# A change to a kernel

A Trainium2 kernel in raw Bass. Each change is traced through the code before it is run; then its result is given, and at the end why.

## The inputs

From the reference program:

~~~python
kernel_name = 'mk_metaformer_d1_conv_nchw96_f94f06'
~~~

The reference program's inputs, by name, type and shape:

~~~text
x: float32 [2, 96, 256, 256]
L0_conv_norm1_w: float32 [96]
L0_conv_norm1_b: float32 [96]
L0_conv_wq: float32 [96, 64]
L0_conv_wk: float32 [96, 64]
L0_conv_wv: float32 [96, 96]
L0_conv_wproj: float32 [96, 96]
L0_conv_norm2_w: float32 [96]
L0_conv_norm2_b: float32 [96]
L0_conv_fc1_w: float32 [96, 192]
L0_conv_fc1_b: float32 [192]
L0_conv_dw_w: float32 [192, 1, 5, 5]
L0_conv_dw_b: float32 [192]
L0_conv_fc2_w: float32 [192, 96]
L0_conv_fc2_b: float32 [96]
L0_ffn_W1: float32 [384, 96]
L0_ffn_b1: float32 [384]
L0_ffn_W2: float32 [96, 384]
L0_ffn_b2: float32 [96]
~~~

## The kernel

This version passes the check below. Parts that the changes do not touch are left out, as marked.

~~~python
import concourse.bass as bass
from concourse import mybir
from contextlib import ExitStack
import numpy as np
B, C, H, W = 2, 96, 256, 256
HEADS, DQ, DV = 4, 16, 24
MLP, FFN = 192, 384
PATCH, STEP = 16, 14
NPOS = 19
LAST = NPOS - 1
PULL = LAST * STEP - (H - PATCH)
NSTRIP = B * NPOS
TOK = PATCH * W
PT = PATCH * PATCH
HP = H + 4
NCH = 16
CW = TOK // NCH
fp32, bf16, fp16, fp8 = mybir.dt.float32, mybir.dt.bfloat16, mybir.dt.float16, mybir.dt.float8e5
ALU, ACT, AX = mybir.AluOpType, mybir.ActivationFunctionType, mybir.AxisListType
def hold(eng, passed, signal, count):
    eng.wait_ge(signal, count)
    eng.sem_inc(passed, 1)
def norm_stage(nc, x, ident, stat_sel, bcast_sel, xhat, rnorm, nblk=B * H * W // TOK):
    ctx = ExitStack()
    with ctx:
        def sb(name, shape, dt=fp32):
            return ctx.enter_context(nc.sbuf_tensor(name, shape, dt))
        def sem(name):
            return ctx.enter_context(nc.semaphore(name))
        X = [sb(f"X{i}", [C, TOK]) for i in range(2)]
        XH = [sb(f"XH{i}", [C, TOK]) for i in range(2)]
        SQ = sb("SQ", [C, 4, 2 * CW])
        STD = sb("STD", [C, CW])
        VR = sb("VR", [C, CW])
        RCP = sb("RCP", [C, 2, CW])
        RES = sb("RES", [C, 2, CW])
        PART = sb("PART", [C, CW], bf16)
        RB = sb("RB", [C, CW], bf16)
        EPS = sb("EPS", [C, 2])
        SSEL = sb("SSEL", [C, NCH, C])
        MEANW = sb("MEANW", [C, C])
        BSEL32 = sb("BSEL32", [C, NCH, C])
        BSEL = sb("BSEL", [C, NCH, C], bf16)
        P = ctx.enter_context(nc.psum_tensor("P0", [128, 8, 512], fp32))
# ... lines 45 to 51 left out
        VSTEPS = 7
        BPI = H * W // TOK
        pair = lambda j: slice(j * 2 * CW, (j + 1) * 2 * CW)
# ... lines 55 to 65 left out
            def where(i):
                b = sp.snap(i // BPI)
                return b, nc.s_assert_within(sp.snap(i - b * BPI), 0, BPI - 1, **in_image)
# ... lines 69 to 92 left out
        def pipeline(eng, front, back):
            front(0, 0, None)
            with eng.Fori(0, nblk // 2 - 1) as k:
                i = eng.snap(k * 2)
                front(1, i + 1, k)
                back(0, i)
                front(0, i + 2, k + 1)
                back(1, i + 1)
            front(1, nblk - 1, nblk // 2 - 1)
            back(0, nblk - 2)
            back(1, nblk - 1)
        @block.tensor
        def _(pe):
            T = nc.tensor
            pe.wait_ge(w_loaded, 48)
            pe.wait_ge(dve_init, 1)
            def front(par, i, k):
                pe.wait_ge(x_loaded[par], 16 if k is None else k * 16 + 16)
                def mean(j):
                    T.matmul(P[0:C, j % 4, :], MEANW[:, :], X[par][:, pair(j)], start=True, stop=True).then_inc(pe_mean, 1)
                for j in range(4):
                    mean(j)
# ... lines 115 to 123 left out
            def back(par, i):
                pe.wait_ge(dve_parts, i + 1)
                for j in range(8):
                    if j >= 2:
                        pe.wait_ge(dve_xh, i * 8 + (j - 1))
                    for c in (2 * j, 2 * j + 1):
                        m = T.matmul(P[0:C, 6 + j % 2, (c % 2) * CW:(c % 2 + 1) * CW], BSEL[:, c, :], RB[:, :], start=True, stop=True)
                    m.then_inc(pe_bc, 1)
            pipeline(pe, front, back)
        @block.scalar
        def _(act):
            A = nc.scalar
            act.wait_ge(dve_init, 1)
            def front(par, i, k):
                for j in range(8):
                    act.wait_ge(dve_cen, i * 8 + (j + 1))
                    if j >= 4:
                        act.wait_ge(pe_var, i * 8 + (j - 3))
                    A.activation(SQ[:, j % 4, :], XH[par][:, pair(j)], ACT.Square).then_inc(act_sq, 1)
                act.wait_ge(pe_var, i * 8 + 8)
                A.activation(STD[:, :], P[0:C, 4 + par, 0:CW], ACT.Sqrt, bias=EPS[:, 0:1]).then_inc(act_std, 1)
                act.wait_ge(dve_step, i * VSTEPS + 3)
                A.activation(STD[:, :], VR[:, :], ACT.Sqrt, bias=EPS[:, 1:2]).then_inc(act_std, 1)
            pipeline(act, front, lambda par, i: None)
        @block.vector
        def _(dve):
            V = nc.vector
# ... lines 151 to 154 left out
            def centre(par, i):
                for j in range(8):
                    dve.wait_ge(pe_mean, i * 8 + (j + 1))
                    V.tensor_tensor(XH[par][:, pair(j)], X[par][:, pair(j)], P[0:C, j % 4, :], ALU.subtract).then_inc(dve_cen, 1)
            def chain(par, i):
                v0 = i * VSTEPS
                steps = [0]
                def small(ins):
                    steps[0] += 1
                    ins.then_inc(dve_step, 1)
                    dve.wait_ge(dve_step, v0 + steps[0])
# ... lines 166 to 181 left out
            def back(par, i):
                for j in range(8):
                    dve.wait_ge(pe_bc, i * 8 + (j + 1))
                    V.tensor_tensor(XH[par][:, pair(j)], XH[par][:, pair(j)], P[0:C, 6 + j % 2, :], ALU.mult).then_inc(dve_xh, 1)
            centre(0, 0)
            chain(0, 0)
# ... lines 188 to 202 left out
QK_STEP = {2: 0, 3: 2, 4: 4, 5: 6, 6: 8, 7: 10, 0: 15, 1: 17}
OUT_STEP = {4: 1, 5: 3, 6: 5, 7: 7, 0: 12, 1: 14, 2: 16, 3: 18}
GROUPS = ((0, 5), (5, 10), (10, 15), (15, NPOS))
GROUP_STEP = (6, 11, 16, 1)
NCK = 8
CKC = W // NCK
CK = CKC * PATCH
def attention_stage(nc, xhat, rnorm, n1w, n1b, wq, wk, wv, wproj, ident, share, qrows, sums, x2map, nstrip=NSTRIP):
    ctx = ExitStack()
    with ctx:
        def sb(name, shape, dt=fp32):
            return ctx.enter_context(nc.sbuf_tensor(name, shape, dt))
        def sem(name):
            return ctx.enter_context(nc.semaphore(name))
        XH = sb("XHS", [C, 2, PATCH, W])
        RN = sb("RNS", [C, PATCH, W])
        Y = sb("Y", [C + 1, W, PATCH])
        QS = sb("QS", [128, TOK])
        KS = sb("KS", [128, TOK])
        QB = sb("QB", [128, TOK], bf16)
        KB = sb("KB", [128, TOK], bf16)
        ACCO = sb("ACCO", [128, W, PATCH])
        OS = sb("OS", [128, NPOS, PT])
        RB = sb("RBC", [128, 2, 5, PT])
        RS = sb("RSC", [128, 2, 5 * 8])
        SH = sb("SH", [128, NPOS * 8])
        TOP = sb("TOP", [128, 5 * STEP * STEP])
        TOP0 = sb("TOPA", [128, 2 * STEP])
        EDGE = sb("EDGE", [128, 5 * 2 * PATCH])
        EDGE0 = sb("EDGEA", [128, STEP * PATCH])
        WQKV = sb("WQKV", [C + 1, 2 * 128])
        RAW = sb("RAW", [C, 2 * 128])
        NW = sb("NW", [C, 2])
        WP = sb("WP", [128, C])
        IDN = sb("IDN", [128, 128])
        MSK = sb("MSK", [128, 1])
        QF = sb("QF", [128, PT])
        V = sb("V", [128, 2, 2, 128])
        NM = sb("NM", [128, 2, 128])
        PROB = sb("PROB", [128, 2, 4, 2 * PT])
        P = ctx.enter_context(nc.psum_tensor("P1", [128, 8, 512], fp32))
        B_S, B_ST, B_O, B_MV, B_CK = (0, 1, 2, 0), (3, 4), 5, 6, 7
        (w_loaded, x_loaded, rn_loaded, sh_loaded, stored) = (sem(n) for n in (
            "w_loaded", "x_loaded", "rn_loaded", "sh_loaded", "stored"))
        (sums_in, recip_out, rb_loaded, sp_passed) = (sem(n) for n in ("sums_in", "recip_out", "rb_loaded", "sp_passed"))
        ks_loaded = [sem(f"ks_loaded{i}") for i in range(4)]
        (dve_init, dve_w, dve_step, dve_qf, dve_max, dve_qb, dve_kb, dve_rs, dve_rsh, dve_out) = (sem(n) for n in (
            "dve_init", "dve_w", "dve_step", "dve_qf", "dve_max", "dve_qb", "dve_kb", "dve_rs", "dve_rsh", "dve_out"))
        (pe_bias, pe_qk, pe_v, pe_s, pe_mt, pe_st, pe_pv, pe_out) = (sem(n) for n in (
            "pe_bias", "pe_qk", "pe_v", "pe_s", "pe_mt", "pe_st", "pe_pv", "pe_out"))
        (act_qs, act_exp, act_os, act_v) = (sem(n) for n in ("act_qs", "act_exp", "act_os", "act_v"))
        (pool_y, pool_step, pool_grp, pool_passed) = (sem(n) for n in ("pool_y", "pool_step", "pool_grp", "pool_passed"))
        W_LOADS = 5 + 3 + HEADS
        PADS = 32
        NWINS = nstrip * NPOS
        assert nstrip % 2 == 0
        left = lambda j: min(j * STEP, W - PATCH)
        win = lambda j, a=0, b=PT: slice(left(j) * PATCH + a, left(j) * PATCH + b)
        ck = lambda c: slice(c * CK, (c + 1) * CK)
        last_win = lambda c: max(j for j in range(NPOS) if left(j) < (c + 1) * CKC)
        first_new = lambda j: (left(j) + PATCH - 1) // CKC
        heads = lambda t, o: t[:, o:o + 128].rearrange("c (h d) -> c h d", h=HEADS)
        in_image = dict(skip_runtime_bounds_check_because="windows and strips lie in the image by their shapes")
        def counter(eng, k):
            if k is None:
                return lambda s, per, off: s * per + off
            base = {}
            def count(s, per, off):
                if per not in base:
                    base[per] = eng.snap(k * (2 * per))
                return base[per] + (s * per + off)
            return count
        def strips(eng, body):
            body(0, counter(eng, None), None, False, True)
            with eng.Fori(0, nstrip // 2 - 1) as k:
                n = counter(eng, k)
                body(1, n, k, True, True)
                body(2, n, k, True, True)
            body(nstrip - 1, counter(eng, None), None, True, False)
        block = ctx.enter_context(nc.Block())
        @block.sync
        def _(sp):
            def load(dst, src):
                sp.dma_start(dst, src).then_inc(w_loaded, 16)
# ... lines 287 to 307 left out
            def place(s, k):
                if k is None:
                    return s // NPOS, s % NPOS, min(s % NPOS * STEP, H - PATCH)
                u = sp.snap(k * 2 + s)
                b = sp.snap(u // NPOS)
                i = nc.s_assert_within(sp.snap(u - b * NPOS), 0, LAST, **in_image)
                return b, i, nc.s_assert_within(sp.snap(i * STEP - (i // LAST) * PULL), 0, H - PATCH, **in_image)
            def keys(s, n, c):
                hold(sp, sp_passed, act_qs, n(s, NCK, c + 1))
                for h in range(HEADS):
                    sp.dma_start(KS[32 * h:32 * h + DQ, ck(c)], QS[32 * h + DQ:32 * h + 2 * DQ, ck(c)]).then_inc(ks_loaded[c % 4], 16)
            def spread(s, n, q, first):
                j0, j1 = GROUPS[q]
# ... lines 321 to 328 left out
                hold(sp, sp_passed, dve_rsh, n(s, 4, q + 1))
                sp.dma_start(sums[sl, 0:HEADS * PT * nw].rearrange("(p e) -> p e", p=128), RS[:, sl, 0:8 * nw]).then_inc(recip_out, 16)
                hold(sp, sp_passed, recip_out, n(s, 64, 16 * q + 16))
                for h in range(HEADS):
                    sp.dma_start(RB[32 * h:32 * h + 32, sl, 0:nw, :].rearrange("p j t -> p (j t)"),
                                 sums[sl:sl + 1, h * PT * nw:(h + 1) * PT * nw].to_broadcast([32, PT * nw])).then_inc(rb_loaded, 16)
            def store(s, k, side):
                b, i, r = place(s, k)
                half = slice(side * (W // 2), (side + 1) * (W // 2))
                src = XH[:, s % 2, :, half]
                if k is None:
                    dst = x2rows[:, b, 2 + r:2 + r + PATCH, half]
                else:
                    dst = x2rows[:, bass.ds(b, 1), bass.ds(nc.s_assert_within(sp.snap(r + 2), 2, H - PATCH + 2, **in_image), PATCH), half]\
                        .rearrange("c a r w -> c (a r) w")
                sp.dma_start(dst, src).then_inc(stored, 16)
            def fetch(s, k, side):
                b, i, r = next_place(s, k)
                half = slice(side * (W // 2), (side + 1) * (W // 2))
                if k is None:
                    src = xhat[:, b, r * W:r * W + TOK].rearrange("c (r w) -> c r w", w=W)
                else:
                    tok = bass.ds(nc.s_assert_within(sp.snap(r * W), 0, (H - PATCH) * W, **in_image), TOK)
                    src = xhat[:, bass.ds(b, 1), tok].rearrange("c a (r w) -> (c a) r w", w=W)
                sp.dma_start(XH[:, (s + 1) % 2, :, half], src[:, :, half]).then_inc(x_loaded, 16)
            def next_place(s, k):
                return place(s + 1, k)
            def body(s, n, k, prev, follow):
                keys(s, n, 2)
                if prev:
                    spread(s - 1, n, 3, False)
                    b, i, r = place(s, k)
                    sp.dma_start(SH[:, :], share[i, :, :] if k is None else share[bass.ds(i, 1), :, :].rearrange("a p e -> (a p) e"))\
                      .then_inc(sh_loaded, 16)
                if follow:
                    b, i, r = next_place(s, k)
                    hold(sp, sp_passed, pool_y, n(s, NCK, NCK))
                    src = rnorm[b:b + 1, r * W:r * W + TOK] if k is None else \
                        rnorm[bass.ds(b, 1), bass.ds(nc.s_assert_within(sp.snap(r * W), 0, (H - PATCH) * W, **in_image), TOK)]
                    sp.dma_start(flat(RN[:, :, :]), src.to_broadcast([C, TOK])).then_inc(rn_loaded, 16)
                keys(s, n, 3)
                keys(s, n, 4)
                spread(s, n, 0, not prev)
                keys(s, n, 5)
                hold(sp, sp_passed, stored, n(s, 32, PADS - 16 if prev else PADS))
                if prev:
                    hold(sp, sp_passed, dve_out, n(s, NCK, 0))
                    store(s - 1, k, 1)
                if follow:
                    fetch(s, k, 0)
                keys(s, n, 6)
                hold(sp, sp_passed, stored, n(s, 32, PADS))
                if follow:
                    fetch(s, k, 1)
                keys(s, n, 7)
                spread(s, n, 1, not prev)
                if follow:
                    keys(s + 1, n, 0)
                spread(s, n, 2, False)
                if follow:
                    keys(s + 1, n, 1)
                hold(sp, sp_passed, dve_out, n(s, NCK, 4))
                store(s, k, 0)
# ... lines 392 to 402 left out
        def _(pool):
            G = nc.gpsimd
            def fresh_y(s, n, c, first):
                x = slice(c * CKC, (c + 1) * CKC)
                if c == 0:
                    hold(pool, pool_passed, x_loaded, n(s, 32, 32))
                    hold(pool, pool_passed, rn_loaded, n(s, 16, 16))
                if not first:
                    hold(pool, pool_passed, pe_v, n(s - 1, NPOS, last_win(c) + 1))
                G.tensor_tensor(Y[0:C, x, :], XH[:, s % 2, :, x].rearrange("c r w -> c w r"), RN[:, :, x].rearrange("c r w -> c w r"),
                                ALU.mult).then_inc(pool_y, 1)
            split = lambda t, m: t.rearrange("p (x r) -> p x r", r=m)
            o_all = OS[:, :, :].rearrange("p j (x r) -> p j x r", r=PATCH)
            r_all = [RB[:, i, :, :].rearrange("p j (x r) -> p j x r", r=PATCH) for i in range(2)]
            def group(s, n, q, kind, step, prev):
                j0, j1 = GROUPS[q]
                jm = min(j1, LAST)
# ... lines 420 to 444 left out
                def put(ins):
                    done[0] += 1
                    ins.then_inc(pool_step, 1)
                def settle():
                    hold(pool, pool_passed, pool_step, step + done[0])
# ... lines 450 to 470 left out
                return done[0]
            def body(s, n, kind, kind_before, step, prev, follow):
                if prev:
                    step += group(s - 1, n, 3, kind_before, step, s > 1)
                step += group(s, n, 0, kind, step, prev)
                step += group(s, n, 1, kind, step, prev)
                if follow:
                    for c in range(4):
                        fresh_y(s + 1, n, c, False)
                step += group(s, n, 2, kind, step, prev)
                if follow:
                    for c in range(4, NCK):
                        fresh_y(s + 1, n, c, False)
                return step
            KINDS = [0 if i == 0 else 2 if i == LAST else 1 for i in range(NPOS)]
            STEPS_MID = (2 + 6) + (1 + 6) + (1 + 3) + (1 + 3)
# ... lines 487 to 512 left out
        def _(pe):
            T = nc.tensor
            pe.wait_ge(w_loaded, 16 * W_LOADS)
            T.matmul(P[C:C + 1, B_CK, 0:2 * 128], NW[:, 1:2], RAW[:, :], start=True, stop=True).then_inc(pe_bias, 1)
            pe.wait_ge(dve_w, 1)
            yf = Y[:, :, :].rearrange("c x r -> c (x r)")
            af = ACCO[:, :, :].rearrange("p x r -> p (x r)")
            def queries_keys(s, n, c, outs):
                pe.wait_ge(pool_y, n(s, NCK, c + 1))
                if c > 0 or s > 0:
                    pe.wait_ge(act_qs, n(s, NCK, c))
                if outs is not None:
                    pe.wait_ge(dve_out, outs)
                T.matmul(P[:, B_CK, :], WQKV[:, 0:128], yf[:, ck(c)], start=True, stop=True).then_inc(pe_qk, 1)
            def project(s, n, c, kept, outs):
                pe.wait_ge(pool_grp, n(s, 4, c // 2 + 1))
                pe.wait_ge(act_qs, kept)
                if outs is not None:
                    pe.wait_ge(dve_out, outs)
                T.matmul(P[0:C, B_CK, :], WP[:, :], af[:, ck(c)], start=True, stop=True).then_inc(pe_out, 1)
            def values(j):
                for half in range(2):
                    v = T.matmul(P[:, B_MV, PT + half * 128:PT + half * 128 + 128], yf[:, win(j, half * 128, half * 128 + 128)],
                                 WQKV[:, 128:256], start=True, stop=True)
                v.then_inc(pe_v, 1)
            def scores(j, *hs):
                for half in range(2):
                    for h in hs:
                        hr = slice(32 * h, 32 * h + 32)
                        m = T.matmul(P[:, B_S[h], half * PT:(half + 1) * PT],
                                     QB[hr, win(j, half * 128, half * 128 + 128)], KB[hr, win(j)], start=True, stop=True)
                m.then_inc(pe_s, 1)
            def maxima():
                for half in range(2):
                    m = T.transpose(P[:, B_MV, half * 128:half * 128 + 128], NM[:, half, :], IDN[:, :])
                m.then_inc(pe_mt, 1)
            def scores_t(j, pair):
                for half in range(2):
                    for h in (2 * pair, 2 * pair + 1):
                        hr = slice(32 * h, 32 * h + 32)
                        m = T.matmul(P[:, B_ST[h % 2], half * PT:(half + 1) * PT],
                                     KS[hr, win(j, half * 128, half * 128 + 128)], QF[hr, :], start=True, stop=True)
                m.then_inc(pe_st, 1)
            def weigh(par):
                for half in range(2):
                    for h in range(HEADS):
                        m = T.matmul(P[32 * h:32 * h + 32, B_O, 0:PT], V[:, par, half, 32 * h:32 * h + 32],
                                     PROB[:, par, h, half * PT:(half + 1) * PT],
                                     start=(half == 0), stop=(half == 1))
                m.then_inc(pe_pv, 1)
            def body(s, n, k, prev, follow):
                kept, outs = 2, -4
                for j in range(NPOS):
                    par = (s * NPOS + j) % 2
                    more = follow or j < LAST
                    nj = (j + 1) % NPOS
                    pe.wait_ge(dve_max, n(s, 4 * NPOS, 4 * j + 4))
                    pe.wait_ge(act_v, n(s, NPOS, j + 1))
                    maxima()
                    if more:
                        pe.wait_ge(dve_kb, n(s, NCK, NCK * ((j + 1) // NPOS) + first_new(nj) + 1))
                        scores(nj, 0, 1, 2)
                    for c, at in QK_STEP.items():
                        if at == j and (c > 1 or follow):
                            queries_keys(s + (c < 2), n, c, n(s, NCK, outs) if prev or outs > 0 else None)
                            kept += 1
                    for c, at in OUT_STEP.items():
                        if at == j and (c < 4 or prev):
                            project(s - (c > 3), n, c, n(s, NCK, kept), n(s, NCK, outs) if prev or outs > 0 else None)
                            outs += 1
                        elif at == j:
                            outs += 1
                    pe.wait_ge(dve_qf, n(s, NPOS, j + 1))
                    if prev or j > 0:
                        pe.wait_ge(act_exp, n(s, 4 * NPOS, 4 * j))
                    scores_t(j, 0)
                    if more:
                        pe.wait_ge(dve_max, n(s, 4 * NPOS, 4 * j + 5))
                        scores(nj, 3)
                    if prev or j > 0:
                        if prev or j > 1:
                            pe.wait_ge(act_os, n(s, NPOS, j - 1))
                        weigh(1 - par)
                    if more:
                        values(nj)
                    pe.wait_ge(act_exp, n(s, 4 * NPOS, 4 * j + 2))
                    scores_t(j, 1)
            n0 = counter(pe, None)
            queries_keys(0, n0, 0, None)
            queries_keys(0, n0, 1, None)
            pe.wait_ge(dve_kb, 1)
            scores(0, 0, 1, 2)
            values(0)
            pe.wait_ge(dve_max, 1)
            scores(0, 3)
            strips(pe, body)
            last = nstrip - 1
            pe.wait_ge(act_exp, 4 * NWINS)
            pe.wait_ge(act_os, NWINS - 1)
            weigh((NWINS - 1) % 2)
            for c in range(4, NCK):
                project(last, n0, c, nstrip * NCK, last * NCK + c)
        @block.scalar
        def _(act):
            A = nc.scalar
            def keep_qk(s, n, c, first):
                act.wait_ge(pe_qk, n(s, NCK, c + 1))
                if not first:
                    act.wait_ge(dve_qf, n(s - 1, NPOS, last_win(c) + 1))
                A.activation(QS[:, ck(c)], P[:, B_CK, :], ACT.Copy).then_inc(act_qs, 1)
            def keep_v(s, n, j, par):
                act.wait_ge(pe_v, n(s, NPOS, j + 1))
                A.activation(V[:, par, :, :], P[:, B_MV, PT:2 * PT].rearrange("p (a c) -> p a c", a=2), ACT.Copy).then_inc(act_v, 1)
            def keep_o(s, n, j, first):
                act.wait_ge(pe_pv, n(s, NPOS, j + 1))
                starts = [g[0] for g in GROUPS]
                if j in starts and not first:
                    act.wait_ge(pool_grp, n(s - 1, 4, starts.index(j) + 1))
                A.activation(OS[:, j, :], P[:, B_O, 0:PT], ACT.Copy).then_inc(act_os, 1)
            def body(s, n, k, prev, follow):
                for j in range(NPOS):
                    par = (s * NPOS + j) % 2
                    for c, at in QK_STEP.items():
                        if at == j and (c > 1 or follow):
                            keep_qk(s + (c < 2), n, c, not prev and c > 1)
                    for u in range(4):
                        if u == 2:
                            if prev and j == 0:
                                keep_o(s - 1, n, LAST, k is None and s == 1)
                            elif j > 0:
                                keep_o(s, n, j - 1, not prev)
                            if follow or j < LAST:
                                keep_v(s, n, j + 1, 1 - par)
                        if u % 2 == 0:
                            act.wait_ge(pe_st, n(s, 2 * NPOS, 2 * j + u // 2 + 1))
                        A.activation(PROB[:, par, u, :], P[:, B_ST[u % 2], :], ACT.Exp, scale=DQ ** -0.5).then_inc(act_exp, 1)
            n0 = counter(act, None)
            keep_qk(0, n0, 0, True)
            keep_qk(0, n0, 1, True)
            keep_v(0, n0, 0, 0)
            strips(act, body)
            keep_o(nstrip - 1, n0, LAST, False)
        @block.vector
        def _(dve):
            V_ = nc.vector
            V_.memset(RAW[:, :], 0.0)
            V_.memset(WP[:, :], 0.0)
            V_.memset(ACCO[:, :, :], 0.0)
            V_.memset(KS[:, :], 1.0)
            V_.memset(Y[C:C + 1, :, :], 1.0)
            V_.memset(NM[:, :, :], 0.0).then_inc(dve_init, 1)
            dve.wait_ge(w_loaded, 16 * W_LOADS)
            V_.tensor_scalar(WQKV[0:C, :], RAW[:, :], NW[:, 0:1], None, ALU.mult)
            dve.wait_ge(pe_bias, 1)
            V_.tensor_copy(WQKV[C:C + 1, :], P[C:C + 1, B_CK, 0:2 * 128]).then_inc(dve_step, 1)
            dve.wait_ge(dve_step, 1)
            V_.memset(heads(WQKV, 128)[C:C + 1, :, DV:DV + 1], 1.0).then_inc(dve_w, 1)
            def queries16(s, n, c):
                dve.wait_ge(act_qs, n(s, NCK, c + 1))
                V_.tensor_copy(QB[:, ck(c)], QS[:, ck(c)]).then_inc(dve_qb, 1)
            def keys16(s, n, c):
                dve.wait_ge(ks_loaded[c % 4], n(s, 2 * 64, 64 * (c // 4) + 64))
                V_.tensor_scalar(KB[:, ck(c)], KS[:, ck(c)], MSK[:, 0:1], None, ALU.mult).then_inc(dve_kb, 1)
            def query_row(s, n, j):
                dve.wait_ge(pe_mt, n(s, NPOS, j + 1))
                V_.scalar_tensor_tensor(QF[:, :], QS[:, win(j)], MSK[:, 0:1], P[:, B_MV, 0:PT], ALU.mult, ALU.subtract).then_inc(dve_qf, 1)
            def row_max(s, n, j):
                for u in range(4):
                    if u in (0, 3):
                        dve.wait_ge(pe_s, n(s, 2 * NPOS, 2 * j + u // 3 + 1))
                    V_.tensor_reduce(NM[:, :, 32 * u + DQ], P[:, B_S[u], :].rearrange("p (a m) -> p a m", a=2),
                                     axis=AX.X, op=ALU.max).then_inc(dve_max, 1)
            def shares(s, n, q, first):
                j0, j1 = GROUPS[q]
                r = RS[:, q % 2, 0:8 * (j1 - j0)]
                dve.wait_ge(sums_in, n(s, 256, 64 * q + 64))
                V_.reciprocal(r, r).then_inc(dve_rs, 1)
                if q == 0 and not first:
                    dve.wait_ge(sh_loaded, n(s, 16, 0))
                dve.wait_ge(dve_rs, n(s, 4, q + 1))
                V_.tensor_tensor(r, r, SH[:, 8 * j0:8 * j1], ALU.mult).then_inc(dve_rsh, 1)
            def residual(s, n, c):
                dve.wait_ge(pe_out, n(s, NCK, c + 1))
                x = XH[:, s % 2, :, c * CKC:(c + 1) * CKC]
                V_.tensor_tensor(x, P[0:C, B_CK, :].rearrange("c (w r) -> c r w", r=PATCH), x, ALU.add).then_inc(dve_out, 1)
            def body(s, n, k, prev, follow):
                for j in range(NPOS):
                    query_row(s, n, j)
                    if follow or j < LAST:
                        row_max(s, n, j + 1)
                    for c, at in QK_STEP.items():
                        if at == j - 1 and (c > 1 or follow):
                            queries16(s + (c < 2), n, c)
                    for c, at in OUT_STEP.items():
                        if at == j and (c < 4 or prev):
                            residual(s - (c > 3), n, c)
                    for q, at in enumerate(GROUP_STEP):
                        if at == j and (q < 3 or prev):
                            shares(s - (q > 2), n, q, not prev)
                    for c, at in QK_STEP.items():
                        if c == 1 and j == 0:
                            keys16(s, n, 1)
                        elif c != 1 and at == j - 2 and (c > 1 or follow):
                            keys16(s + (c < 2), n, c)
# ... lines 717 to 726 left out
RO, RI = 10, 14
WX, WI = 5, 9
NWIN = 52
WP2 = WX * NWIN + 4
MSTRIP = 26
MPULL = MSTRIP * RO - H
NS2 = B * MSTRIP
KW, MW = RI * WI, RO * WX
TI, TO = RI * WP2, RO * W
FT = 2 * W
NF = TO // FT
XF = 43
NX = (W + XF - 1) // XF
NL = RI * W // FT
NB = (NWIN + 7) // 8
NG = NWIN // 4
GP = 8
NCG = C // (2 * GP)
def map_stage(nc, x, n2w, n2b, fc1w, fc1b, dww, dwb, fc2w, fc2b, w1, b1, w2, b2, ident, stat_sel, bcast_sel, taps, inside,
              x2map, out, nstrip=NS2):
    ctx = ExitStack()
    with ctx:
        def sb(name, shape, dt=fp32):
            return ctx.enter_context(nc.sbuf_tensor(name, shape, dt))
        def sem(name):
            return ctx.enter_context(nc.semaphore(name))
        X2 = sb("X2", [C, RI * W])
        XN = sb("XN", [C + 1, WP2, RI])
        T = sb("T", [C, 3 * TO])
        Y1 = sb("Y1", [128, MLP, NWIN])
        WC = sb("WC", [KW + 1, MLP * MW + 64 - MW])
        Z2 = sb("Z2", [128, C, NWIN])
        Z = sb("Z", [C, 2, WX * NWIN * RO])
        SQ = sb("SQ2", [C, 4, FT])
        STD = sb("STD2", [C, CW])
        STD3 = sb("STD3", [C, CW])
        RCP = sb("RCP2", [C, CW])
        RES = sb("RES2", [C, CW])
        PART = sb("PART2", [C, CW], bf16)
        RB = [sb(f"RB2{i}", [C, CW], bf16) for i in range(2)]
# ... lines 767 to 770 left out
        EPS = sb("EPSB", [C, 1])
        NW = sb("NW2", [C, 3])
        FC1 = sb("FC1", [C + 1, MLP])
        FB = sb("FB", [C + 1, MLP])
# ... lines 775 to 777 left out
        BQ = sb("BQ", [128, 4], fp8)
        BF = sb("BF", [128, 4])
        IDN = sb("IDN2", [128, 128])
        SSEL = sb("SSEL2", [C, NCH - 1 + C])
        MEANW = sb("MEANW2", [C, C])
        BSEL = sb("BSEL2", [C, NCH, C], bf16)
        P = ctx.enter_context(nc.psum_tensor("P2", [128, 8, 512], fp32))
        y1f = Y1[:, :, :].rearrange("p c w -> p (c w)")
        TAPS = y1f[0:26, 0:MW * (KW + 1)].rearrange("t (m k) -> t m k", m=MW)
        DW = y1f[0:26, 6400:6400 + MLP]
# ... lines 788 to 791 left out
        BR = y1f[0:128, 9000:9004]
        xnf = XN[:, :, :].rearrange("c w r -> c (w r)")
        xrow = lambda j: XN[0:C, 2:2 + W, 2 * j:2 * j + 2]
        CN = Z2[0:C, :, :].rearrange("p c w -> p (c w)")[:, 0:TO]
# ... lines 796 to 808 left out
        W_LOADS = 21
        VSTEPS = 5
        NZ = 6
        def zcols(k):
            return k // NZ, k % NZ * 44, min(k % NZ * 44 + 44, WX * NWIN)
        fch = lambda j: slice(j * FT, (j + 1) * FT)
        def tch(half, j):
            return bass.ds(half + j * FT, FT)
        def half_of(eng, u):
            if isinstance(u, int):
                return u % 3 * TO
            return nc.s_assert_within(eng.snap((u - (u // 3) * 3) * TO), 0, 2 * TO, **in_image)
# ... lines 821 to 825 left out
            def load(dst, src):
                sp.dma_start(dst, src).then_inc(w_loaded, 16)
# ... lines 828 to 856 left out
            def top_of(t):
                return t * RO - (t // (MSTRIP - 1)) * MPULL
            def rows_of(u, b):
                return nc.s_assert_within(sp.snap(top_of(nc.s_assert_within(sp.snap(u - b * MSTRIP), 0, MSTRIP - 1, **in_image)) * W),
                                          0, (H - RO) * W, **in_image)
            def fetch_map(u):
                b = sp.snap(u // MSTRIP)
                sp.dma_start(X2[:, :], x2map[:, bass.ds(b, 1), bass.ds(rows_of(u, b), RI * W)]
                             .rearrange("c a n -> c (a n)")).then_inc(x2_loaded, 16)
            def store(u):
                b0 = sp.snap(u // MSTRIP)
                hold(sp, sp_passed, pool_out, sp.snap(u * NF + NF + 2))
                sp.dma_start(ov[:, bass.ds(b0, 1), bass.ds(rows_of(u, b0), TO)].rearrange("c a n -> c (a n)"),
                             T[:, bass.ds(half_of(sp, u), TO)]).then_inc(stored, 16)
# ... lines 871 to 896 left out
        def _(pool):
            G = nc.gpsimd
            def begin(u):
                n = u * 16 + 16 if isinstance(u, int) else pool.snap(u * 16 + 16)
                pool.wait_ge(xo_loaded, n)
                pool.wait_ge(x2_loaded, n)
                t = T[:, bass.ds(half_of(pool, u), TO)].rearrange("c (r w) -> c r w", w=W)
                G.tensor_tensor(t, t, X2[:, 2 * W:2 * W + TO].rearrange("c (r w) -> c r w", w=W), ALU.add).then_inc(pool_x, 1)
            def end(u):
                o0 = u * NF if isinstance(u, int) else pool.snap(u * NF)
                half = half_of(pool, u)
                for j in range(NF):
                    pool.wait_ge(dve_y, o0 + (j + 1))
                    G.tensor_tensor(T[:, tch(half, j)], T[:, tch(half, j)], Y16[:, j % 2, :], ALU.add).then_inc(pool_out, 1)
# ... lines 911 to 917 left out
        def _(pe):
            M = nc.tensor
# ... lines 920 to 926 left out
            def mean2(v, j):
                if j == 0:
                    pe.wait_ge(x2_loaded, v * 16 + 16)
                if j >= 2:
                    pe.wait_ge(dve_cen, v * NL + (j - 1))
                M.matmul(P[0:C, 4 + j % 2, :], MEANW[:, :], X2[:, fch(j)], start=True, stop=True).then_inc(pe_mean, 1)
            def var2(v, j):
                pe.wait_ge(act_sq, v * NL + (j + 1))
                for c in (2 * j, 2 * j + 1):
                    m = M.matmul(P[0:C, 7, 0:CW], SSEL[:, NCH - 1 - c:NCH - 1 - c + C], SQ[:, 2 + j % 2, (c % 2) * CW:(c % 2 + 1) * CW],
                                 start=(c == 0), stop=(c == RI - 1))
                m.then_inc(pe_var, 1)
            def spread2(v, j):
                if j == 0:
                    pe.wait_ge(dve_parts2, v + 1)
                if j >= 2:
                    pe.wait_ge(dve_xn, v * NL + (j - 1))
                for c in (2 * j, 2 * j + 1):
                    m = M.matmul(P[0:C, 5 + j % 2, (c % 2) * CW:(c % 2 + 1) * CW], BSEL[:, c, :], RB[0][:, :], start=True, stop=True)
                m.then_inc(pe_bc, 1)
            def fc2(nx, j):
                if j >= 2:
                    pe.wait_ge(dve_sum, nx + (j - 1))
                px = slice(XF * j * RO, min(XF * (j + 1), W) * RO)
                for half in range(2):
                    m = M.matmul(P[0:C, j % 2, 0:px.stop - px.start], FC2[:, half, :], Z[:, half, px], start=(half == 0), stop=(half == 1))
                m.then_inc(pe_fc2, 1)
            def mean3(half3, n5, nx, j):
                if j == 0:
                    pe.wait_ge(dve_sum, nx + NX)
                if j >= 2:
                    pe.wait_ge(dve_cen3, n5 + (j - 1))
                M.matmul(P[0:C, 2 + j % 2, :], MEANW[:, :], T[:, tch(half3, j)], start=True, stop=True).then_inc(pe_mean3, 1)
            def var3(n5, j):
                pe.wait_ge(act_sq3, n5 + (j + 1))
                for c in (2 * j, 2 * j + 1):
                    m = M.matmul(P[0:C, 4, 0:CW], SSEL[:, NCH - 1 - c:NCH - 1 - c + C], SQ[:, j % 2, (c % 2) * CW:(c % 2 + 1) * CW],
                                 start=(c == 0), stop=(c == 2 * NF - 1))
                m.then_inc(pe_var3, 1)
            def spread3(n5, j):
                if j >= 1:
                    pe.wait_ge(dve_t8, n5 + j)
                for c in (2 * j, 2 * j + 1):
                    m = M.matmul(P[0:C, 4, (c % 2) * CW:(c % 2 + 1) * CW], BSEL[:, c, :], RB[1][:, :], start=True, stop=True)
                m.then_inc(pe_bc3, 1)
            def hidden(n5, j):
                hold(pe, pe_passed, dve_t8, n5 + (j + 1))
                if j >= 1:
                    hold(pe, pe_passed, act_h, n5 + j)
                for f in range(3):
                    m = M.matmul(P[:, f, :], W1Q[:, f * 128:(f + 1) * 128], T8[:, j % 2, :], start=True, stop=True)
                m.then_inc(pe_h, 1)
            def output(n5, j):
                hold(pe, pe_passed, dve_h8, n5 + (j + 1))
                if j >= 1:
                    hold(pe, pe_passed, act_y, n5 + j)
                for f in range(3):
                    m = M.matmul(P[0:C, 3, :], W2Q[:, f, :], H8[:, f, :], start=(f == 0), stop=(f == 2))
                m.then_inc(pe_y, 1)
            def windows(v, *rs):
                for r in rs:
                    if r == 0:
                        pe.wait_ge(in_loaded, v * 16 + 16)
                        pe.wait_ge(dve_xn, v * NL + NL)
                    if r >= 3:
                        pe.wait_ge(act_win, v * (2 * NG) + (r - 2))
                    for i in range(2):
                        w = 2 * r + i
                        m = M.matmul(P[0:KW, 5 + (r + 2) % 3, i * MLP:(i + 1) * MLP],
                                     xnf[:, RI * WX * w:RI * WX * w + KW], FC1[:, :], start=True, stop=True)
                    m.then_inc(pe_win, 1)
            def second_half(n1, n5, nx, half3, v):
                def beside(piece, *js):
                    if v is not None:
                        for j in js:
                            piece(v, j)
# ... lines 1003 to 1052 left out
                def beside(piece, *js):
                    if v is not None:
                        for j in js:
                            piece(v, j)
# ... lines 1057 to 1107 left out
        def _(act):
            A = nc.scalar
            act.wait_ge(dve_w, 1)
            def square2(v, j):
                act.wait_ge(dve_cen, v * NL + (j + 1))
                if j >= 2:
                    act.wait_ge(pe_var, v * NL + (j - 1))
                A.activation(SQ[:, 2 + j % 2, :], X2[:, fch(j)], ACT.Square).then_inc(act_sq, 1)
            def std2(v):
                act.wait_ge(pe_var, v * NL + NL)
                A.activation(STD[:, :], P[0:C, 7, 0:CW], ACT.Sqrt, bias=EPS[:, 0:1]).then_inc(act_std, 1)
            def square3(n5, j):
                act.wait_ge(dve_cen3, n5 + (j + 1))
                if j >= 2:
                    act.wait_ge(pe_var3, n5 + (j - 1))
                A.activation(SQ[:, j % 2, :], CN[:, fch(j)], ACT.Square).then_inc(act_sq3, 1)
            def hidden16(n5, j):
                act.wait_ge(pe_h, n5 + (j + 1))
                if j >= 1:
                    act.wait_ge(dve_h8, n5 + j)
                A.activation(H16[:, :, :], P[:, 0:3, :], ACT.Copy).then_inc(act_h, 1)
            def out16(n5, j):
                act.wait_ge(pe_y, n5 + (j + 1))
                act.wait_ge(pool_out, n5 + max(2, j + 1))
                A.activation(Y16[:, j % 2, :], P[0:C, 3, :], ACT.Copy).then_inc(act_y, 1)
            def windows(v, *rs):
                for r in rs:
                    act.wait_ge(pe_win, v * (2 * NG) + (r + 1))
                    A.activation(Y1[0:KW, :, 2 * r:2 * r + 2],
                                 P[0:KW, 5 + (r + 2) % 3, 0:2 * MLP].rearrange("p (w c) -> p c w", w=2), ACT.Gelu).then_inc(act_win, 1)
# ... lines 1138 to 1153 left out
                def beside(*rs):
                    if v is not None:
                        windows(v, *rs)
# ... lines 1157 to 1192 left out
        def _(dve):
            V = nc.vector
# ... lines 1195 to 1218 left out
                def small(ins):
                    steps[0] += 1
                    ins.then_inc(dve_step, 1)
                    fill(steps[0])
                    dve.wait_ge(dve_step, v0 + steps[0])
# ... lines 1224 to 1232 left out
            def centre2(v, j):
                if j == 0:
                    dve.wait_ge(pool_x, v + 1)
                dve.wait_ge(pe_mean, v * NL + (j + 1))
                V.tensor_tensor(X2[:, fch(j)], X2[:, fch(j)], P[0:C, 4 + j % 2, :], ALU.subtract).then_inc(dve_cen, 1)
            def scale2(v, j):
                dve.wait_ge(pe_bc, v * NL + (j + 1))
                V.tensor_tensor(xrow(j), X2[:, fch(j)].rearrange("c (r w) -> c w r", w=W),
                                P[0:C, 5 + j % 2, :].rearrange("c (r w) -> c w r", w=W), ALU.mult).then_inc(dve_xn, 1)
            def add_fc2(half3, nx, j):
                dve.wait_ge(pe_fc2, nx + (j + 1))
                x0, x1 = XF * j, min(XF * (j + 1), W)
                t = T[:, bass.ds(half3, TO)].rearrange("c (y x) -> c y x", x=W)[:, :, x0:x1]
                V.scalar_tensor_tensor(t, P[0:C, j % 2, 0:(x1 - x0) * RO].rearrange("c (x y) -> c y x", y=RO), NW[:, 2:3], t,
                                       ALU.add, ALU.add).then_inc(dve_sum, 1)
            def centre3(half3, n5, j):
                dve.wait_ge(pe_mean3, n5 + (j + 1))
                V.tensor_tensor(CN[:, fch(j)], T[:, tch(half3, j)], P[0:C, 2 + j % 2, :], ALU.subtract).then_inc(dve_cen3, 1)
            def scale3(n5, j):
                hold(dve, dve_passed, pe_bc3, n5 + (j + 1))
                if j >= 2:
                    hold(dve, dve_passed, pe_h, n5 + (j - 1))
                V.tensor_tensor(T8[:, j % 2, :], CN[:, fch(j)], P[0:C, 4, :], ALU.mult, saturate=False).then_inc(dve_t8, 1)
            def hidden8(n5, j):
                if j >= 1:
# ... lines 1258 to 1268 left out
            def out16(n5, j):
                dve.wait_ge(act_y, n5 + (j + 1))
                V.tensor_scalar(Y16[:, j % 2, :], Y16[:, j % 2, :], BF[0:C, 3:4], None, ALU.add).then_inc(dve_y, 1)
            def back(n7, *qs):
                for q in qs:
                    w0, nw = 8 * q, min(8, NWIN - 8 * q)
                    bank = 4 + 2 * (q % 2)
                    dve.wait_ge(pe_zt, n7 + (q + 1))
                    p = P[0:C, bank:bank + 2, :].rearrange("c a (w h m) -> c (a w) h m", w=4, h=2)
                    for half in range(2):
                        z = Z[:, half, MW * w0:MW * (w0 + nw)].rearrange("c (w m) -> c w m", m=MW)
                        V.tensor_tensor(z, p[:, 0:nw, half, 0:MW], z, ALU.add).then_inc(dve_z, 1)
            def first_half(n7, steps2, v):
                if v is None:
                    back(n7, *range(NB))
                    return
                for j in range(NL):
                    centre2(v, j)
                dve.wait_ge(act_std, v + 1)
                parts(STD, RB[0], CW, steps2, dve_parts2, lambda i: back(n7, i - 1))
                back(n7, 5, 6)
            def second_half(n1, n5, nx, half3, steps3, v):
                def beside(piece, *js):
                    if v is not None:
                        for j in js:
                            piece(v, j)
# ... lines 1295 to 1332 left out
def constants():
# ... lines 1334 to 1350 left out
    share = np.stack([np.concatenate([np.tile(np.concatenate(row[a:b]).reshape(32, -1), (HEADS, 1)) for a, b in GROUPS], 1)
# ... lines 1352 to 1366 left out
def kernel(**inputs):
# ... lines 1368 to 1373 left out
    t = {n: nc.dram_tensor(n, a.shape, fp32, kind="ExternalInput").ap() for n, a in arrays.items()}
# ... lines 1375 to 1377 left out
    xhat = nc.dram_tensor("xhat", (C, B, H * W), fp32, kind="Internal").ap()
    rnorm = nc.dram_tensor("rnorm", (B, H * W), fp32, kind="Internal").ap()
    sums = nc.dram_tensor("sums", (2, HEADS * 5 * PT), fp32, kind="Internal").ap()
    x2map = nc.dram_tensor("x2map", (C, B, HP * W), fp32, kind="Internal").ap()
    out = nc.dram_tensor("out", (B, C, H, W), fp32, kind="ExternalOutput").ap()
# ... lines 1383 to 1391 left out
~~~

## The check

Each version is built for the chip and then run in the instruction-level simulator with its race detector on. The run must end, and the outputs must be finite and agree with the reference within bounds. A version can fail by a data race, a semaphore race, a deadlock, NaN or inf, wrong values, a read of memory that it has not written, or a refusal by the build. The simulator fills memory that was never written with NaN and refuses most reads of bytes that still belong to an earlier tile.

## Change 1, to the kernel above

~~~diff
--- before.py
+++ after.py
@@ -241,7 +241,7 @@
         NM = sb("NM", [128, 2, 128])
         PROB = sb("PROB", [128, 2, 4, 2 * PT])
         P = ctx.enter_context(nc.psum_tensor("P1", [128, 8, 512], fp32))
-        B_S, B_ST, B_O, B_MV, B_CK = (0, 1, 2, 0), (3, 4), 5, 6, 7
+        B_ST, B_S, B_MT, B_OV, B_CK = (0, 1, 2, 3), (4, 5, 4, 5), 5, 6, 7
         (w_loaded, x_loaded, rn_loaded, sh_loaded, stored) = (sem(n) for n in (
             "w_loaded", "x_loaded", "rn_loaded", "sh_loaded", "stored"))
         (sums_in, recip_out, rb_loaded, sp_passed) = (sem(n) for n in ("sums_in", "recip_out", "rb_loaded", "sp_passed"))
@@ -532,7 +532,7 @@
                 T.matmul(P[0:C, B_CK, :], WP[:, :], af[:, ck(c)], start=True, stop=True).then_inc(pe_out, 1)
             def values(j):
                 for half in range(2):
-                    v = T.matmul(P[:, B_MV, PT + half * 128:PT + half * 128 + 128], yf[:, win(j, half * 128, half * 128 + 128)],
+                    v = T.matmul(P[:, B_OV, PT + half * 128:PT + half * 128 + 128], yf[:, win(j, half * 128, half * 128 + 128)],
                                  WQKV[:, 128:256], start=True, stop=True)
                 v.then_inc(pe_v, 1)
             def scores(j, *hs):
@@ -544,19 +544,19 @@
                 m.then_inc(pe_s, 1)
             def maxima():
                 for half in range(2):
-                    m = T.transpose(P[:, B_MV, half * 128:half * 128 + 128], NM[:, half, :], IDN[:, :])
+                    m = T.transpose(P[:, B_MT, half * 128:half * 128 + 128], NM[:, half, :], IDN[:, :])
                 m.then_inc(pe_mt, 1)
-            def scores_t(j, pair):
+            def scores_t(j):
                 for half in range(2):
-                    for h in (2 * pair, 2 * pair + 1):
+                    for h in range(HEADS):
                         hr = slice(32 * h, 32 * h + 32)
-                        m = T.matmul(P[:, B_ST[h % 2], half * PT:(half + 1) * PT],
+                        m = T.matmul(P[:, B_ST[h], half * PT:(half + 1) * PT],
                                      KS[hr, win(j, half * 128, half * 128 + 128)], QF[hr, :], start=True, stop=True)
                 m.then_inc(pe_st, 1)
             def weigh(par):
                 for half in range(2):
                     for h in range(HEADS):
-                        m = T.matmul(P[32 * h:32 * h + 32, B_O, 0:PT], V[:, par, half, 32 * h:32 * h + 32],
+                        m = T.matmul(P[32 * h:32 * h + 32, B_OV, 0:PT], V[:, par, half, 32 * h:32 * h + 32],
                                      PROB[:, par, h, half * PT:(half + 1) * PT],
                                      start=(half == 0), stop=(half == 1))
                 m.then_inc(pe_pv, 1)
@@ -567,11 +567,10 @@
                     more = follow or j < LAST
                     nj = (j + 1) % NPOS
                     pe.wait_ge(dve_max, n(s, 4 * NPOS, 4 * j + 4))
-                    pe.wait_ge(act_v, n(s, NPOS, j + 1))
                     maxima()
                     if more:
                         pe.wait_ge(dve_kb, n(s, NCK, NCK * ((j + 1) // NPOS) + first_new(nj) + 1))
-                        scores(nj, 0, 1, 2)
+                        scores(nj, 0)
                     for c, at in QK_STEP.items():
                         if at == j and (c > 1 or follow):
                             queries_keys(s + (c < 2), n, c, n(s, NCK, outs) if prev or outs > 0 else None)
@@ -583,32 +582,35 @@
                         elif at == j:
                             outs += 1
                     pe.wait_ge(dve_qf, n(s, NPOS, j + 1))
+                    if more:
+                        scores(nj, 1)
                     if prev or j > 0:
                         pe.wait_ge(act_exp, n(s, 4 * NPOS, 4 * j))
-                    scores_t(j, 0)
+                    scores_t(j)
                     if more:
-                        pe.wait_ge(dve_max, n(s, 4 * NPOS, 4 * j + 5))
-                        scores(nj, 3)
+                        pe.wait_ge(dve_max, n(s, 4 * NPOS, 4 * j + 6))
+                        scores(nj, 2, 3)
+                    pe.wait_ge(act_v, n(s, NPOS, j + 1))
+                    if prev or j > 1:
+                        pe.wait_ge(act_os, n(s, NPOS, j - 1))
                     if prev or j > 0:
-                        if prev or j > 1:
-                            pe.wait_ge(act_os, n(s, NPOS, j - 1))
                         weigh(1 - par)
                     if more:
                         values(nj)
-                    pe.wait_ge(act_exp, n(s, 4 * NPOS, 4 * j + 2))
-                    scores_t(j, 1)
             n0 = counter(pe, None)
             queries_keys(0, n0, 0, None)
             queries_keys(0, n0, 1, None)
             pe.wait_ge(dve_kb, 1)
-            scores(0, 0, 1, 2)
+            scores(0, 0)
+            scores(0, 1)
+            pe.wait_ge(dve_max, 2)
+            scores(0, 2, 3)
             values(0)
-            pe.wait_ge(dve_max, 1)
-            scores(0, 3)
             strips(pe, body)
             last = nstrip - 1
             pe.wait_ge(act_exp, 4 * NWINS)
             pe.wait_ge(act_os, NWINS - 1)
+            pe.wait_ge(act_v, NWINS)
             weigh((NWINS - 1) % 2)
             for c in range(4, NCK):
                 project(last, n0, c, nstrip * NCK, last * NCK + c)
@@ -622,30 +624,28 @@
                 A.activation(QS[:, ck(c)], P[:, B_CK, :], ACT.Copy).then_inc(act_qs, 1)
             def keep_v(s, n, j, par):
                 act.wait_ge(pe_v, n(s, NPOS, j + 1))
-                A.activation(V[:, par, :, :], P[:, B_MV, PT:2 * PT].rearrange("p (a c) -> p a c", a=2), ACT.Copy).then_inc(act_v, 1)
+                A.activation(V[:, par, :, :], P[:, B_OV, PT:2 * PT].rearrange("p (a c) -> p a c", a=2), ACT.Copy).then_inc(act_v, 1)
             def keep_o(s, n, j, first):
                 act.wait_ge(pe_pv, n(s, NPOS, j + 1))
                 starts = [g[0] for g in GROUPS]
                 if j in starts and not first:
                     act.wait_ge(pool_grp, n(s - 1, 4, starts.index(j) + 1))
-                A.activation(OS[:, j, :], P[:, B_O, 0:PT], ACT.Copy).then_inc(act_os, 1)
+                A.activation(OS[:, j, :], P[:, B_OV, 0:PT], ACT.Copy).then_inc(act_os, 1)
             def body(s, n, k, prev, follow):
                 for j in range(NPOS):
                     par = (s * NPOS + j) % 2
                     for c, at in QK_STEP.items():
                         if at == j and (c > 1 or follow):
                             keep_qk(s + (c < 2), n, c, not prev and c > 1)
+                    act.wait_ge(pe_st, n(s, NPOS, j + 1))
                     for u in range(4):
-                        if u == 2:
-                            if prev and j == 0:
-                                keep_o(s - 1, n, LAST, k is None and s == 1)
-                            elif j > 0:
-                                keep_o(s, n, j - 1, not prev)
-                            if follow or j < LAST:
-                                keep_v(s, n, j + 1, 1 - par)
-                        if u % 2 == 0:
-                            act.wait_ge(pe_st, n(s, 2 * NPOS, 2 * j + u // 2 + 1))
-                        A.activation(PROB[:, par, u, :], P[:, B_ST[u % 2], :], ACT.Exp, scale=DQ ** -0.5).then_inc(act_exp, 1)
+                        A.activation(PROB[:, par, u, :], P[:, B_ST[u], :], ACT.Exp, scale=DQ ** -0.5).then_inc(act_exp, 1)
+                    if prev and j == 0:
+                        keep_o(s - 1, n, LAST, k is None and s == 1)
+                    elif j > 0:
+                        keep_o(s, n, j - 1, not prev)
+                    if follow or j < LAST:
+                        keep_v(s, n, j + 1, 1 - par)
             n0 = counter(act, None)
             keep_qk(0, n0, 0, True)
             keep_qk(0, n0, 1, True)
@@ -675,11 +675,11 @@
                 V_.tensor_scalar(KB[:, ck(c)], KS[:, ck(c)], MSK[:, 0:1], None, ALU.mult).then_inc(dve_kb, 1)
             def query_row(s, n, j):
                 dve.wait_ge(pe_mt, n(s, NPOS, j + 1))
-                V_.scalar_tensor_tensor(QF[:, :], QS[:, win(j)], MSK[:, 0:1], P[:, B_MV, 0:PT], ALU.mult, ALU.subtract).then_inc(dve_qf, 1)
+                V_.scalar_tensor_tensor(QF[:, :], QS[:, win(j)], MSK[:, 0:1], P[:, B_MT, 0:PT], ALU.mult, ALU.subtract).then_inc(dve_qf, 1)
             def row_max(s, n, j):
                 for u in range(4):
-                    if u in (0, 3):
-                        dve.wait_ge(pe_s, n(s, 2 * NPOS, 2 * j + u // 3 + 1))
+                    if u < 3:
+                        dve.wait_ge(pe_s, n(s, 3 * NPOS, 3 * j + u + 1))
                     V_.tensor_reduce(NM[:, :, 32 * u + DQ], P[:, B_S[u], :].rearrange("p (a m) -> p a m", a=2),
                                      axis=AX.X, op=ALU.max).then_inc(dve_max, 1)
             def shares(s, n, q, first):
~~~

### Trace

1. Hunks in order.
- Bank map: `B_ST` = 0..3, `B_S` = (4,5,4,5), `B_MT` = 5, `B_OV` = 6, `B_CK` = 7.
- `values`: writes bank 6, columns 256:512.
- `maxima`: writes bank 5, columns 0:256. `scores_t`: four heads, banks 0..3, one `pe_st` increment per window. `weigh`: bank 6, columns 0:256.
- PE body: `act_v` wait moved down, `scores(nj, 0)` after `maxima()`.
- PE body: `scores(nj, 1)` after the `dve_qf` wait, `scores(nj, 2, 3)` after `dve_max >= 4j+6`; the `act_exp >= 4j+2` wait is removed; prologue split into three `scores` calls; epilogue gains `act_v >= NWINS`.
- ACT: `keep_v`, `keep_o` read bank 6; four Exp after one `pe_st` wait; `keep_o`, `keep_v` moved after them.
- DVE: `query_row` reads bank 5; `row_max` waits on `pe_s`, three per window.

2. Counts. Let g = 19s + j be the window number; `n(s, per, off)` is `s*per + off`. Each window gives 3 `pe_s`, 4 `dve_max`, 1 `pe_st`, 4 `act_exp`, and 1 each of `pe_v`, `pe_pv`, `act_v`, `act_os`. `row_max(s, n, j+1)` at j = 18 waits for 57s + 57 + u + 1, which equals 3(g+1) + u + 1. `pe_st` uses `n(s, NPOS, j+1)` = g+1. The strides agree with the increments. NWINS = 38·19 = 722.

3. Bank 4 (heads 0 and 2). `scores(nj, 0)` follows `pe.wait_ge(dve_max, 4g+4)`, so the reduce of head 2 of window g has ended. `scores(nj, 2, 3)` follows `dve_max >= 4g+6`: window g+1 supplies increments 4g+5 (head 0) and 4g+6 (head 1). g = 0: value 6; g = 100: value 406; g = 720: value 2886. Head 0's read is finished before head 2 overwrites the bank.

4. Bank 5 (heads 1, 3 and the transposed maxima). Sequence per trip: `maxima()` after `dve_max >= 4g+4` (head 3 of window g read); `query_row` after `pe_mt >= g+1`; `scores(nj, 1)` after `dve_qf >= g+1`; reduce u = 1 after `pe_s >= 3(g+1)+2`; head 3 after `dve_max >= 4g+6`; reduce u = 3. Question: u = 3 has no wait of its own. The wait at u = 2 is `pe_s >= 3(g+1)+3`, raised by the last matmul of `scores(nj, 2, 3)`. The Trainium skill, "TensorE: Matmul & The Clock Gate", states that matmuls start and end in program order, so that increment covers all four matmuls, and u = 3 is issued after that wait.

5. Row tiles sharing a bank. The Trainium skill, "PSUM — Partial Sum Buffer", warns that writes from different row tiles into one bank need synchronisation. In `scores_t` each row tile `hr` has its own bank 0..3. In `scores(nj, 2, 3)` rows 64:96 go to bank 4 and rows 96:128 to bank 5. Head 0 then head 2 on bank 4 are linked through `pe_s` and `dve_max >= 4g+6`; head 2 then the next head 0 through `dve_max >= 4g+8`. The full-height transpose and head 1 on bank 5 are linked by `pe_mt` and `dve_qf`. Every such pair has a semaphore chain between.

6. `NM` and `QF`. `row_max(g+1)` overwrites `NM`, which `maxima()` reads; it follows `query_row(g)`, which waited on `pe_mt >= g+1`. `query_row(g+1)` overwrites `QF`, which `scores_t(g)` reads. It needs `maxima(g+1)`, which needs `dve_max >= 4g+8`, which needs the third `pe_s` of window g+1, issued after `scores_t(j)`. In-order completion on PE carries it.

7. Banks 0..3. `scores_t(g)` follows `act_exp >= 4g`: all Exp reads of window g−1 are done. For g = 0 the banks have no earlier reader in this stage, since `B_S` left them. The Exp reads follow `pe_st >= g+1` and cover columns 0:512, both halves written. The removed `act_exp >= 4j+2` wait guarded reuse of banks 3 and 4 within one window, which no longer occurs.

8. Bank 6, PE against ACT. In trip g PE writes `weigh(g−1)` then `values(g+1)`. Earlier readers are `keep_v(g)` and `keep_o(g−2)`, both in ACT trip g−1; they are covered by `act_v >= g+1` and `act_os >= g−1`. Question: `keep_o(g−1)` waits only for `pe_pv >= g` and reads columns 0:256; can it overlap `values(g+1)`, writing columns 256:512 of the same bank and quadrants? PE issues `values(nj)` directly after `weigh` with no wait between. ACT trip g: four Exp after `pe_st >= g+1`, then `keep_o` with `act.wait_ge(pe_pv, n(s, NPOS, j + 1))`. Neither `pe_st` nor `pe_pv` is raised after `values(nj)`; the `pe_v` wait stands in `keep_v`, which comes after `keep_o`. First case: g = 1, `weigh` of window 0 gives `pe_pv` = 1, `values(2)` follows, and `keep_o(0, n, 0, True)` reads `P[:, 6, 0:256]` with nothing ordering it against those two matmuls. The same holds for g = 100 (`pe_pv` = 100) up to g = 720; g = 721 has no `values`. The PSUM page states that a TensorE write and a ScalarE read on one bank and quadrant collide even on disjoint columns. This pair is an unordered bank conflict. Before the change the two lived in banks 5 and 6.

9. Accumulation bits in bank 6. `weigh` half 0 starts each head in its own quadrant, half 1 accumulates; `values` with `start=True` comes after the group has closed and clears bits only, leaving the data for `keep_o`. Values are unaffected by this.

10. `V` and `PROB`. `keep_v(g+1)` overwrites slot 1−par, read by `weigh(g−1)`; it waits on `pe_v >= g+2` from `values(g+1)`, issued after that `weigh`. `weigh(g−1)` needs `act_v >= g` and `act_exp >= 4g`, both waited. Exp(g) overwrites `PROB[:, par]`, read by `weigh(g−2)` in trip g−1, before `scores_t(g)`. All closed by printed waits.

11. Deadlock. PE needs `dve_max >= 4g+6`, from DVE after `query_row(g)` and two `pe_s` already issued. `scores(nj, 0)` needs `dve_kb` as before. PE needs `act_v >= g+1`, from ACT trip g−1, which needs `values(g)` from PE trip g−1. `keep_qk` at the head of ACT trip g needs `queries_keys` early in PE trip g, whose waits do not depend on later ACT work. Prologue: `keep_v(0)` needs `values(0)`, now after `dve_max >= 2`; the DVE prologue, lines 717 to 726, is left out. Epilogue: `act_v` reaches 1 + 721 = 722 = NWINS. The printed lines form no cycle.

12. Weighing. Counts, banks 0..5 and the SBUF buffers close. The one open pair is `keep_o` reading bank 6 against `values(nj)` writing bank 6, unordered on every schedule from window g = 1. The bytes are disjoint and the Exp instructions may delay the read in time, so a pass is possible only if bank-level ordering goes unchecked. The forecast is a PSUM bank conflict reported as a data race.

Verdict before the run: it fails with a data race (chance of passing: 22 in 100).

### Result

The version failed with a data race.

~~~text
PsumBankConflict: PSUM bank conflict (core 0): Activation READ(P1) and the earlier PE WRITE(P1) both use PSUM bank 6, partitions 0-31, and nothing orders them: the earlier instruction is PE instruction #1342 and engine Activation is only synchronized with PE instructions through #1340.
Prior Instruction I-3134 :  PE Matmult out=[dt.float32@P1_set+3456:[[4096, 128], [1, 128]]] in=[dt.float32@WQKV_set+128:[[256, 97], [1, 128]], dt.float32@Y_set+576:[[4096, 97], [1, 128]]] start_tensor_calc=True stop_tensor_calc=True tile_size=(128, 128) tile_position=(0, 0)  update:S[pe_v]++1
Current Instruction I-6296 : ACT Activation wait:S[pe_pv]>=1 out=[dt.float32@OS_set:[[4864, 128], [1, 256]]] in=[dt.float32@P1_set+3072:[[4096, 128], [1, 256]], 0, 1, 0] func=ActivationFunctionType.Copy  update:S[act_os]++1
~~~

## Trying a fix

Step 8 found this fault. The Activation read is `keep_o` of window 0, waiting on `pe_pv` >= 1; PE #1342, the Matmult that raises `pe_v`, is the second matmul of `values(2)`, past #1340, in bank 6. `values` must precede `weigh`, so that `pe_pv` covers both.

~~~diff
--- before.py
+++ after.py
@@ -594,8 +594,8 @@
                     if prev or j > 1:
                         pe.wait_ge(act_os, n(s, NPOS, j - 1))
+                    if more:
+                        values(nj)
                     if prev or j > 0:
                         weigh(1 - par)
-                    if more:
-                        values(nj)
             n0 = counter(pe, None)
             queries_keys(0, n0, 0, None)
~~~

`pe_pv` now follows both writers of bank 6, and ACT issues `keep_v` after `keep_o`, so both reads, and the overwrite of `V`, come after `weigh`. The next trip's `act_v` and `act_os` waits still precede both writers. No count changes. `values` needs nothing from `weigh`, so no cycle forms, and its closed groups leave their data in place. The left-out DVE prologue and later stages remain a modest risk. Chance of passing: 87 in 100.

The patched version passed the check.

The run confirms that every bank conflict the simulator saw is gone; the patched version was not run on a chip. The patch cures the fault by real order and keeps the rest of the change. What it gives up is the overlap of `keep_o` with `values(nj)`, which was the fault itself. The cause's "`values` must precede `weigh`" is too strong: a wait on `pe_v` for `values(nj)` before the copy in `keep_o` would also order the pair.

## Why change 1 failed

The rule that decides the case comes from the Trainium skill, "PSUM — Partial Sum Buffer": two engines on one bank and quadrant collide even on disjoint columns. In the original kernel `B_O` = 5 and `B_MV` = 6 kept the pair apart.

A chip would be harmed when the accesses overlap (not run): that page reports `PSUM_COLLISION`, status 1004, and mostly wrong read data.

The trace in hindsight. Step 8 decided it, and it also noted that the `pe_v` wait stands in `keep_v`, after `keep_o`. One statement in it is too wide: `keep_o` does not wait only for `pe_pv`, since at the first window of a group, after the first strip, it also waits on `pool_grp`. That count belongs to the strip before and does not order the read against `values(nj)`, so the step's finding stands.

The result settles the doubt in step 12: the check goes by bank and partition range, so disjoint columns give no pass. Step 11 left the DVE prologue open as left-out lines; the patched version, which differs only in the order of `values` and `weigh` on PE, ran to its end with the same prologue, so its counts meet the new waits there.

To carry over. When a change packs two matmul outputs into one PSUM bank, check each ScalarE or VectorE read of that bank against every TensorE write to the same bank and quadrant, and not only against the write of its own columns. With semaphores, the read can wait on an increment carried by the write itself or by a later matmul, or the write can wait until the read is done.
